# A change to a kernel

A Trainium2 kernel in raw Bass for eight cores. Each change is traced through the code before it is run; then its result is given, and at the end why.

## The inputs

From the reference program:

~~~python
kernel_name = 'mk_seq_postln_d1_jaxref_1024_cd1a77'
~~~

The reference program's inputs, by name, type and shape, before any split over the cores:

~~~text
L0_attn_x: float32 [16, 2048, 1024]
L0_attn_w_qkv: float32 [1024, 3072]
L0_attn_w_out: float32 [2048, 1024]
L0_attn_alpha: float32 [16]
L0_attn_beta: float32 [16]
L0_ffn_w_gate: int32 [3072, 1024]
L0_ffn_w_up: int32 [3072, 1024]
L0_ffn_w_down: int32 [1024, 3072]
~~~

## The kernel

This version passes the check below. Parts that the changes do not touch are left out, as marked.

~~~python
import numpy as np
import ml_dtypes
from contextlib import ExitStack
import concourse.bass as bass
import concourse.mybir as mybir
from concourse.bass_utils import run_bass_kernel_spmd
F32 = mybir.dt.float32
BF16 = mybir.dt.bfloat16
I32 = mybir.dt.int32
AF = mybir.ActivationFunctionType
OP = mybir.AluOpType
NCORE = 8
SEQ = 2
T = 2048
DM = 1024
NH = 16
ST = 512
NST = T // ST
NCH = ST // 128
NJ = DM // 128
NU = 3072 // 128
NCK = NU // 2
NPR = NJ // 2
NSG = SEQ * NST
NR = 14
NR0 = 8
NHELD = 3
W_STEPS = 2 * NJ
N_STEPS = NU
NSTEP = NSG * W_STEPS + (NSG - 1) * N_STEPS
S127_2 = float(np.float32(1.0) / (np.float32(127.0) * np.float32(127.0)))
INV_EPS = 1.0e6
CV = {
# ... lines 34 to 40 left out
PE_PRO = ("k0 q0 v0 k1 den0.0 den0.1 q1 v1 tx0 tx1 tx2 tx3 k2 hk0 den1.0 den1.1 "
# ... lines 42 to 45 left out
PE_CY = ("k0 w0 v0 w1 q0 n0.0 den0.0 n0.1 den0.1 k1 n1.0 n1.1 v1 q1 "
# ... lines 47 to 49 left out
ACT_PRO = ("ek0 eq0 ek1 rc0.0 rc0.1 eq1 ex0 ex1 ex2 ex3 ek2 rc1.0 rc1.1 xk0 "
# ... lines 51 to 55 left out
ACT_CY = ("ek0 sqa0 eq0 sqa1 rc0.0 rc0.1 ek1 sqb0 eq1 sqb1 "
# ... lines 57 to 59 left out
DVE_PRO = ("kphi0 sk0.0 sk0.1 qphi0 dr0.0 dr0.1 kv0 sv0.0 sv0.1 stc0 nu0.0 "
# ... lines 61 to 73 left out
DVE_CY = ("kphi0 sk0.0 sk0.1 z0.0 z0.1 z0.2 z0.3 kv0 sv0.0 sv0.1 z1.0 z1.1 "
# ... lines 75 to 82 left out
PE_END = ("w0 w1 n0.0 n0.1 n1.0 n1.1 g0 g1 g2 g3 g4 g5 g6 g7 g8 g9 g10 g11 "
          "g12 g13 g14 g15 g16 g17 g18 g19 g20 g21 g22 g23 f0 f1 f2 f3")
ACT_END = ("sqa0 sqa1 s0 s1 sqb0 s2 sqb1 s3 s4 s5 s6 s7 s8 s9 s10 s11 s12 s13 "
           "s14 s15 s16 s17 s18 s19 s20 s21 s22 s23 fsq0 fsq1 fsq2 fsq3")
DVE_END = ("z0.0 z0.1 z0.2 z0.3 z1.0 z1.1 nma0 z1.2 z1.3 nma1 y0 y1 r0.0 r0.1 "
# ... lines 88 to 91 left out
FROM_NEXT = ("k", "v", "q", "den", "ek", "eq", "rc", "kphi", "sk", "kv", "sv",
             "qphi", "dr", "stc", "nu", "of", "wp", "tx",
             "ex")
HELD = ("hk", "hv", "hq", "xk", "xv", "xq")
W_PARTS = {"wa": range(0, 4), "wb": range(4, 6), "wc": range(6, NJ)}
FROM_LAST = ("n", "r", "nmb", "sqb", "o")
def steps(pro, first, cyc, end):
    for cy in range(-1, NSG):
        order = pro if cy < 0 else first if cy == 0 else cyc
        for tok in (order if cy + 1 < NSG else end).split():
            kind = tok.rstrip("0123456789.")
            nums = tok[len(kind):].split(".")
            sg = cy
            if kind in FROM_NEXT:
                sg = cy + 1
            elif kind in FROM_LAST:
                sg = cy - 1
            elif kind in HELD:
                sg = 1
            if 0 <= sg < NSG:
                yield kind, sg, int(nums[0]), int(nums[-1])
def w_step(sg, h2, j):
    return (0 if sg == 0 else W_STEPS + 40 * (sg - 1)) + h2 * NJ + j
def n_step(sg, h2, m):
    return W_STEPS + 40 * sg + (W_STEPS if sg + 1 < NSG else 0) + h2 * NCK + m
def ring_source(n):
    if n < W_STEPS:
        return "w", 0, n // NJ, n % NJ
    sg, r = divmod(n - W_STEPS, 40)
    if sg + 1 < NSG:
        if r < W_STEPS:
            return "w", sg + 1, r // NJ, r % NJ
        r -= W_STEPS
    return "n", sg, r // NCK, r % NCK
def g_last(m):
    return 0
def u_last(m):
    return 0
def d_last(i):
    return 1 if i % 3 == 2 else 0
def gu_cast(kind, M):
    last = g_last if kind == "g" else u_last
    return M // NCK <= last(M % NCK)
def gu_stored(kind, M):
    last = g_last if kind == "g" else u_last
    return M // NCK == last(M % NCK)
def is_cast(n):
    kind, sg, h2, i = ring_source(n)
    return sg == 0 if kind == "w" else sg <= d_last(h2 * NCK + i)
def is_stored(n):
    kind, sg, h2, i = ring_source(n)
    return sg == (0 if kind == "w" else d_last(h2 * NCK + i))
def ring_slot(n):
    return n % NR0 if n < W_STEPS else (n - W_STEPS) % NR
def ring_last(n):
    if n < W_STEPS + NR0:
        return n - NR0
    return n - NR if n >= W_STEPS + NR else -1
def ring_next(n):
    return n + NR0 if n < W_STEPS else n + NR
def ring_loads(n):
    return 16 * sum(is_cast(k) == is_cast(n) and ring_slot(k) == ring_slot(n)
                    for k in range(n + 1))
def held(idx):
    return NPR <= idx < NPR + NHELD
def held_no(t, a):
    return 3 * a + "kvq".index(t)
def live(idx):
    return idx - min(max(idx - NPR, 0), NHELD)
def early(M):
    return 3 <= M < 6
def early_no(kind, M):
    return M - 3 + (3 if kind == "u" else 0)
def gu_before(M):
    return M - 6 if 6 <= M < 9 else M - 3
def gu_loads(kind, M):
    return 16 * sum(gu_cast(kind, k) == gu_cast(kind, M) and not early(k)
                    for k in range(M % 3, M + 1, 3))
def gu_stores(kind, M):
    return 16 * sum(gu_stored(kind, k) and not early(k)
                    for k in range(M % 3, M + 1, 3))
def ring_stores(n):
    return 16 * sum(is_stored(k) and ring_slot(k) == ring_slot(n)
                    for k in range(n + 1))
def build_nc():
    nc = bass.Bass("TRN2", target_bir_lowering=False,
                   dynamic_dma_scratch_size=8192)
    x_in = nc.dram_tensor("x", [SEQ, T, DM], F32, kind="ExternalInput").ap()
    wq_in = nc.dram_tensor("wq", [12, 128, 2048], F32,
                           kind="ExternalInput").ap()
    wo_in = nc.dram_tensor("wo", [W_STEPS, 128, 1024], F32,
                           kind="ExternalInput").ap()
    wg_in = nc.dram_tensor("wg", [NCK, 128, 2048], I32,
                           kind="ExternalInput").ap()
    wu_in = nc.dram_tensor("wu", [NCK, 128, 2048], I32,
                           kind="ExternalInput").ap()
    wd_in = nc.dram_tensor("wd", [N_STEPS, 128, 1024], I32,
                           kind="ExternalInput").ap()
    ab_in = nc.dram_tensor("ab", [1, 2 * NH], F32, kind="ExternalInput").ap()
    cv_in = nc.dram_tensor("cv", [128, 8], F32, kind="ExternalInput").ap()
    ident_in = nc.dram_tensor("ident", [128, 128], BF16,
                              kind="ExternalInput").ap()
    bones_in = nc.dram_tensor("bones", [128, 128], BF16,
                              kind="ExternalInput").ap()
    ones1_in = nc.dram_tensor("ones1", [1, 128], F32, kind="ExternalInput").ap()
    out_d = nc.dram_tensor("out", [SEQ, T, DM], F32, kind="ExternalOutput").ap()
    wq_s = nc.dram_tensor("wq_s", [12, 128, 2048], BF16, kind="Internal").ap()
    wg_s = nc.dram_tensor("wg_s", [NCK, 128, 2048], BF16, kind="Internal").ap()
    wu_s = nc.dram_tensor("wu_s", [NCK, 128, 2048], BF16, kind="Internal").ap()
    wo_s = nc.dram_tensor("wo_s", [W_STEPS, 128, 1024], BF16,
                          kind="Internal").ap()
    wd_s = nc.dram_tensor("wd_s", [N_STEPS, 128, 1024], BF16,
                          kind="Internal").ap()
    ctx = ExitStack()
    e = ctx.enter_context
    def sb(name, cols, dt, parts=128):
        return e(nc.sbuf_tensor(name, [parts, cols], dt))
    cv_sb = sb("cv_sb", 8, F32)
    bones_sb = sb("bones_sb", 128, BF16)
    ident_sb = sb("ident_sb", 128, BF16)
    ones1_sb = sb("ones1_sb", 128, F32, 1)
# ... lines 213 to 217 left out
    wq_buf = sb("wq_buf", 3 * 2048, BF16)
    wg_buf = sb("wg_buf", 3 * 2048, BF16)
    wu_buf = sb("wu_buf", 3 * 2048, BF16)
    ring = sb("ring", NR * 1024, BF16)
    xT = sb("xT", NJ * ST, BF16)
    work = sb("work", NCH * DM, F32)
    ebuf = sb("ebuf", 1024, F32)
    kphi = sb("kphi", 1024, F32)
    kvb = sb("kvb", 1024, F32)
    qb = [sb(f"qb{i}", 1024, F32) for i in range(2)]
    runs = sb("runs", 8 * ST, F32)
    denr = [sb(f"denr{i}", 1024, BF16) for i in range(2)]
    denc = [sb(f"denc{i}", 1024, F32) for i in range(2)]
    concat = sb("concat", 2 * NJ * ST, BF16)
    y1T = sb("y1T", NJ * ST, BF16)
    xy = [sb(f"xy{i}", NCH * DM, BF16) for i in range(3)]
    sgb = [sb(f"sgb{i}", ST, BF16) for i in range(4)]
    hbuf = sb("hbuf", NU * ST, BF16)
    junk = sb("junk", DM, BF16)
    stat = sb("stat", 48, F32)
    for name, (idx, val) in CV.items():
        nc.const_aps.register(F32, val, cv_sb[:, idx:idx + 1])
    A_ps = e(nc.psum_tensor("A_ps", [128, 1024], F32))
    B_ps = e(nc.psum_tensor("B_ps", [128, 1024], F32))
    C_ps = e(nc.psum_tensor("C_ps", [128, 1024], F32))
    D_ps = e(nc.psum_tensor("D_ps", [128, 1024], F32))
    def bank(c):
        return (C_ps, D_ps)[c // 2][:, (c % 2) * 512:(c % 2) * 512 + 512]
    def w_bank(sg, h2, c):
        if sg == NSG - 1 and h2 == 1:
            return f_bank(c // 2, c % 2)
        return bank(c)
    def n_bank(sg, h2, c):
        return w_bank(sg + 1, h2, c)
    def f_bank(c, h2):
        return (A_ps, B_ps, C_ps, D_ps)[c][:, h2 * 512:h2 * 512 + 512]
    def f_tile(i):
        if i < 14:
            return ring[:, i * 1024:i * 1024 + 1024]
        if i < 22:
            return runs[:, (i - 14) * 512:(i - 14) * 512 + 512].bitcast(BF16)
        return ebuf[:, (i - 22) * 512:(i - 22) * 512 + 512].bitcast(BF16)
    def ring_at(n):
        return ring[:, ring_slot(n) * 1024:ring_slot(n) * 1024 + 1024]
    def wq_home(idx, t):
        if idx == 2:
            return ring[:, NR0 * 1024 + t * 2048:NR0 * 1024 + (t + 1) * 2048]
        buf = wg_buf if idx == 0 else wu_buf if idx == 1 else wq_buf
        return buf[:, t * 2048:(t + 1) * 2048]
    def held_at(t, a):
        if a == 2:
            return wq_home(2, "kqv".index(t)).bitcast(F32)
        o = "kvq".index(t) * 2048 + a * 6144
        return hbuf[:, o:o + 2048].bitcast(F32)
    def gu_home(kind, M):
        if not early(M):
            buf = wg_buf if kind == "g" else wu_buf
            return buf[:, M % 3 * 2048:M % 3 * 2048 + 2048]
        if kind == "u" and M > 3:
            o = 6144 + (0 if M == 4 else 4096)
            return hbuf[:, o:o + 2048]
        o = (0, 4096, 6144)[M - 3] if kind == "g" else 2048
        return ring[:, o:o + 2048]
    def held_bank(n):
        if n >= 6:
            return B_ps if n == 8 else A_ps
        return (C_ps, D_ps)[n % 2]
    def t_bank(c):
        return bank(c).bitcast(BF16).rearrange("p (j t) -> p j t", j=NJ)
    def t_cols(dst, c):
        return dst.ap().rearrange("p (j t) -> p j t", j=NJ)[
            :, :, c * 128:(c + 1) * 128]
    def sem(name):
        return e(nc.semaphore(name))
    s_const = sem("s_const")
    s_x0 = [sem(f"s_x0{i}") for i in range(NCH)]
    s_xbf = [sem(f"s_xbf{i}") for i in range(NSG)]
    s_xt = sem("s_xt")
    s_yt = sem("s_yt")
    s_wq = [sem(f"s_wq{i}") for i in range(3)]
    s_wg = [sem(f"s_wg{i}") for i in range(3)]
    s_wu = [sem(f"s_wu{i}") for i in range(3)]
    s_ring = [sem(f"s_ring{i}") for i in range(NR)]
    c_wq = [sem(f"c_wq{i}") for i in range(12)]
    c_wg = [sem(f"c_wg{i}") for i in range(3)]
    c_wu = [sem(f"c_wu{i}") for i in range(3)]
    c_ring = [sem(f"c_ring{i}") for i in range(NR)]
    s_out = sem("s_out")
    s_wdl = sem("s_wdl")
    s_fin = sem("s_fin")
    st_wq = [sem(f"st_wq{i}") for i in range(12)]
    st_wg = [sem(f"st_wg{i}") for i in range(3)]
    st_wu = [sem(f"st_wu{i}") for i in range(3)]
    st_ring = [sem(f"st_ring{i}") for i in range(NR)]
    p_bc = sem("p_bc")
    p_tx = sem("p_tx")
    p_ty = sem("p_ty")
    p_k = sem("p_k")
    p_v = sem("p_v")
    p_q = sem("p_q")
    p_den = sem("p_den")
    p_held = sem("p_held")
    p_ring = sem("p_ring")
    p_g = sem("p_g")
    p_u = sem("p_u")
    p_f = sem("p_f")
    a_ex = sem("a_ex")
    a_held = sem("a_held")
    a_ey = sem("a_ey")
    a_dec = sem("a_dec")
    a_k = sem("a_k")
    a_q = sem("a_q")
    a_ln = sem("a_ln")
    a_rc = sem("a_rc")
    a_sil = sem("a_sil")
    a_sq = sem("a_sq")
    a_lnv = sem("a_lnv")
    a_rsta = sem("a_rsta")
    a_rstb = sem("a_rstb")
    v_ex = sem("v_ex")
    v_dec = sem("v_dec")
    v_dc = sem("v_dc")
    v_kphi = sem("v_kphi")
    v_kv = sem("v_kv")
    v_q = sem("v_q")
    v_scan = sem("v_scan")
    v_st = sem("v_st")
    v_dr = sem("v_dr")
    v_nu = sem("v_nu")
    v_of = sem("v_of")
    v_z = sem("v_z")
    v_add = sem("v_add")
    v_nma = sem("v_nma")
    v_nmb = sem("v_nmb")
    v_y1 = sem("v_y1")
    v_h = sem("v_h")
    v_r2 = sem("v_r2")
    v_o = sem("v_o")
    def cvap(name, parts=128):
        return cv_sb[0:parts, CV[name][0]:CV[name][0] + 1]
    def ring_landed(eng, n):
        eng.wait_ge((c_ring if is_cast(n) else s_ring)[ring_slot(n)], ring_loads(n))
    def gu_landed(eng, kind, M):
        if early(M):
            eng.wait_ge(c_wq[early_no(kind, M)], 32)
            return
        if kind == "g":
            done = c_wg if gu_cast(kind, M) else s_wg
        else:
            done = c_wu if gu_cast(kind, M) else s_wu
        eng.wait_ge(done[M % 3], gu_loads(kind, M))
    def wq_landed(eng, idx, t):
        if idx < NPR:
            eng.wait_ge(c_wq[3 * idx + t], 16)
        elif idx < 2 * NPR:
            eng.wait_ge(c_wq[9 + t], 16)
        else:
            eng.wait_ge(s_wq[t], 16 * (idx - 2 * NPR + 1))
    def wq_stored(eng, i):
        eng.wait_ge(st_wq[i], 16)
    def gu_kept(eng, kind, m):
        M = (g_last(m) if kind == "g" else u_last(m)) * NCK + m
        if early(M):
            eng.wait_ge(st_wq[early_no(kind, M)], 32)
            return
        eng.wait_ge((st_wg if kind == "g" else st_wu)[m % 3],
                    gu_stores(kind, M))
    def ring_stored(eng, n):
        if is_stored(n):
            eng.wait_ge(st_ring[ring_slot(n)], ring_stores(n))
    def wo_kept(eng, i):
        ring_stored(eng, w_step(0, i // NJ, i % NJ))
    def wd_kept(eng, i):
        ring_stored(eng, n_step(d_last(i), i // NCK, i % NCK))
    def x_t(sg):
        return xT if sg else y1T
    def two(ap):
        return ap.rearrange("p (o t) -> p o t", o=2)
    def q_twice(a, jj):
        return qb[a % 2][:, jj * 512:(jj + 1) * 512].rearrange(
            "p (o t) -> p o t", o=1).broadcast_to([128, 2, 512])
    def ks_runs(jj):
        return runs[:, jj * 2048 + 1024:jj * 2048 + 2048]
    def kv_runs(jj):
        return runs[:, jj * 2048:jj * 2048 + 1024]
    block = e(nc.Block())
    @block.sync
    def _(s):
        for dst, src in ((cv_sb, cv_in), (bones_sb, bones_in),
                         (ident_sb, ident_in), (ones1_sb, ones1_in), (ab_sb, ab_in)):
            s.dma_start(out=dst[:], in_=src).then_inc(s_const, 16)
        def store_wq(i):
            wq_landed(s, i // 3, i % 3)
            s.dma_start(out=wq_s[i], in_=wq_home(i // 3, i % 3)).then_inc(
                st_wq[i], 16)
        def store_ring(n):
            if n < NSTEP and is_stored(n):
                kind, sg, h2, i = ring_source(n)
                ring_landed(s, n)
                s.dma_start(
                    out=wo_s[h2 * NJ + i] if kind == "w" else wd_s[h2 * NCK + i],
                    in_=ring_at(n)).then_inc(st_ring[ring_slot(n)], 16)
        def x_transpose(sg):
            s.wait_ge(s_xbf[sg], 64)
            s.wait_ge(p_q, live(4 * sg))
            for c in range(NCH):
                s.dma_start(
                    out=t_cols(xT, c),
                    in_=xy[sg % 3][:, c * DM:(c + 1) * DM].rearrange(
                        "p (j f) -> p j f", j=NJ),
                    transpose=True).then_inc(s_xt, 16)
        def y1_transpose(sg):
            for c in range(NCH):
                s.wait_ge(v_y1, sg * 4 + c + 1)
                s.wait_ge(p_u, NU * sg)
                s.dma_start(
                    out=t_cols(y1T, c),
                    in_=xy[sg % 3][:, c * DM:(c + 1) * DM].rearrange(
                        "p (j f) -> p j f", j=NJ),
                    transpose=True).then_inc(s_yt, 16)
        def load_wq(idx, t):
            i = 3 * (idx % NPR) + t
            wq_stored(s, i)
            if idx == 2 * NPR:
                wq_stored(s, 9 + t)
            s.wait_ge((p_k, p_q, p_v)[t], live(idx))
            s.dma_start(out=wq_buf[:, t * 2048:(t + 1) * 2048],
                        in_=wq_s[i]).then_inc(s_wq[t], 16)
        def load_gu(M):
            sg, m = divmod(M, NCK)
            slot = M % 3
            for kind, buf, src, used, done in (
                    ("g", wg_buf, wg_s, p_g, s_wg),
                    ("u", wu_buf, wu_s, p_u, s_wu)):
                if gu_cast(kind, M):
                    continue
                gu_kept(s, kind, m)
                if gu_stored(kind, M - 3):
                    gu_kept(s, kind, (M - 3) % NCK)
                s.wait_ge(used, 2 * (M - 2))
                s.dma_start(out=buf[:, slot * 2048:(slot + 1) * 2048],
                            in_=src[m]).then_inc(done[slot], 16)
        def store_gu(kind, M):
            if M >= NSG * NCK or not gu_stored(kind, M):
                return
            st = (st_wg if kind == "g" else st_wu)[M % 3]
            if early(M):
                st = st_wq[early_no(kind, M)]
            gu_landed(s, kind, M)
            s.dma_start(out=(wg_s if kind == "g" else wu_s)[M % NCK],
                        in_=gu_home(kind, M)).then_inc(st, 16)
        def load_ring(n):
            if n >= NSTEP or is_cast(n):
                return
            kind, sg, h2, i = ring_source(n)
            i += h2 * (NJ if kind == "w" else NCK)
            if kind == "w":
                wo_kept(s, i)
            else:
                wd_kept(s, i)
            if ring_last(n) >= 0:
                s.wait_ge(p_ring, ring_last(n) + 1)
                ring_stored(s, ring_last(n))
            else:
                s.wait_ge(v_kv, NPR + NHELD)
                s.wait_ge(a_q, NPR + NHELD)
            if W_STEPS <= n < W_STEPS + NR0:
                kind2, M = (("g", 3), ("u", 3), ("g", 4), ("g", 5))[
                    (n - W_STEPS) // 2]
                s.wait_ge(p_g if kind2 == "g" else p_u, 2 * M + 2)
                gu_kept(s, kind2, M)
            s.dma_start(out=ring_at(n), in_=(wo_s if kind == "w" else wd_s)[i]
                        ).then_inc(s_ring[ring_slot(n)], 16)
        def load_f(i):
            if i == 0:
                s.wait_ge(p_ring, NSTEP)
            elif i == 14:
                s.wait_ge(v_of, 2 * NPR * NSG)
            elif i == 22:
                s.wait_ge(v_q, NPR * NSG)
            wd_kept(s, i)
            s.dma_start(out=f_tile(i), in_=wd_s[i]).then_inc(s_wdl, 16)
        def store_last(c):
            r0 = (NST - 1) * ST + c * 128
            s.wait_ge(v_o, 4 * (NSG - 1) + c + 1)
            s.dma_start(out=out_d[SEQ - 1, r0:r0 + 128, :],
                        in_=work[:, c * DM:(c + 1) * DM]).then_inc(s_fin, 16)
        for i in range(12):
            store_wq(i)
        for n in range(NR0):
            store_ring(n)
        for M in (0, 2, 1):
            store_gu("g", M)
        for M in (0, 2, 1):
            store_gu("u", M)
        for kind, sg, a, b in steps("", PE_C0, PE_CY, PE_END):
            if kind in ("k", "v", "q"):
                idx = sg * NPR + a
                if idx + 1 < NPR * NSG:
                    load_wq(idx + 1, "kqv".index(kind))
                if kind == "q" and a == NPR - 1 and sg + 1 < NSG:
                    x_transpose(sg + 1)
            elif kind == "hk":
                for n in range(NR0, NR0 + 4):
                    store_ring(n)
            elif kind == "hv":
                for n in range(NR0 + 4, 2 * NR0):
                    store_ring(n)
            elif kind == "w" and sg:
                for j in range(NJ):
                    store_ring(w_step(sg, a, j) + 6)
                    load_ring(ring_next(w_step(sg, a, j)))
            elif kind == "n":
                for m in range(6 * b, 6 * b + 6):
                    store_ring(n_step(sg, a, m) + 6)
                    load_ring(ring_next(n_step(sg, a, m)))
                if a == 0 and b == 0 and sg + 1 < NSG:
                    y1_transpose(sg + 1)
            elif kind == "g" and a % 2 == 1:
                m = a // 2
                if sg == 0 and m == 0:
                    store_gu("u", 4)
                    store_gu("g", 3)
                    store_gu("u", 3)
                elif sg == 0 and m == 1:
                    store_gu("g", 4)
                    store_gu("g", 5)
                    store_gu("u", 5)
                elif sg == 0 and (m < 5 or 8 <= m < 11):
                    store_gu("g", m + (4 if m < 5 else 1))
                    store_gu("u", m + (4 if m < 5 else 1))
                if sg == 0 and m == 6:
                    for n in range(W_STEPS, W_STEPS + NR):
                        load_ring(n)
                M = sg * NCK + m + 3
                if M < NSG * NCK:
                    load_gu(M)
                if sg == NSG - 1 and a < 16:
                    for i in range(3):
                        load_f(m * 3 + i)
            elif kind == "f":
                store_last(a)
        s.wait_ge(s_fin, 64)
    @block.gpsimd
    def _(g):
        def cast_x(sg):
            sq, st = divmod(sg, NST)
            if sg >= 3:
                g.wait_ge(v_r2, 8 * (sg - 2))
            for c in range(NCH):
                r0 = st * ST + c * 128
                g.dma_start(out=xy[sg % 3][:, c * DM:(c + 1) * DM],
                            in_=x_in[sq, r0:r0 + 128, :]).then_inc(
                                s_xbf[sg], 16)
        def cast_x0():
            for c in range(NCH):
                g.dma_start(out=xy[0][:, c * DM:(c + 1) * DM],
                            in_=x_in[0, c * 128:c * 128 + 128, :]).then_inc(
                                s_x0[c], 16)
        def cast_wq(i):
            g.dma_start(out=wq_home(i // 3, i % 3),
                        in_=wq_in[i]).then_inc(c_wq[i], 16)
        def cast_gu(kind, M):
            if M >= NSG * NCK or not gu_cast(kind, M):
                return
            slot = M % 3
            buf, src, used, done = ((wg_buf, wg_in, p_g, c_wg) if kind == "g"
                                    else (wu_buf, wu_in, p_u, c_wu))
            if M >= 3:
                g.wait_ge(used, 2 * (gu_before(M) + 1))
                if gu_stored(kind, gu_before(M)):
                    gu_kept(g, kind, gu_before(M) % NCK)
            else:
                a = 0 if kind == "g" else 1
                g.wait_ge((p_k, p_q, p_v)[M], a + 1)
                g.wait_ge(p_held, held_no("kqv"[M], a) + 1)
                wq_stored(g, 3 * a + M)
            g.dma_start(out=buf[:, slot * 2048:(slot + 1) * 2048],
                        in_=src[M % NCK]).then_inc(done[slot], 16)
        def cast_early(kind, M):
            if kind == "u" and M == 4:
                g.wait_ge(a_k, NPR + 2)
            elif kind == "u" and M == 5:
                g.wait_ge(a_q, NPR + 2)
            else:
                n = NJ + (2 if kind == "u" else (0, 4, 6)[M - 3])
                g.wait_ge(p_ring, n + 2)
                ring_stored(g, n)
                ring_stored(g, n + 1)
            g.dma_start(out=gu_home(kind, M),
                        in_=(wg_in if kind == "g" else wu_in)[M]).then_inc(
                            c_wq[early_no(kind, M)], 16)
        def cast_ring(n):
            if n >= NSTEP or not is_cast(n):
                return
            kind, sg, h2, i = ring_source(n)
            if ring_last(n) >= 0:
                g.wait_ge(p_ring, ring_last(n) + 1)
                ring_stored(g, ring_last(n))
            src = wo_in[h2 * NJ + i] if kind == "w" else wd_in[h2 * NCK + i]
            g.dma_start(out=ring_at(n), in_=src).then_inc(
                c_ring[ring_slot(n)], 16)
        def store_out(sg):
            sq, st = divmod(sg, NST)
            for c in range(NCH):
                r0 = st * ST + c * 128
                g.wait_ge(v_o, 4 * sg + c + 1)
                g.dma_start(out=out_d[sq, r0:r0 + 128, :],
                            in_=work[:, c * DM:(c + 1) * DM]).then_inc(
                                s_out, 16)
        cast_x0()
        for i in range(6):
            cast_wq(i)
        cast_x(1)
        for i in range(6, 12):
            cast_wq(i)
        for n in range(NR0):
            cast_ring(n)
        for M in (0, 2, 1):
            cast_gu("g", M)
        for M in (0, 2, 1):
            cast_gu("u", M)
        for n in range(NR0, NR0 + 6):
            cast_ring(n)
        for kind, sg, a, b in steps("", PE_C0, PE_CY, PE_END):
            if kind == "w":
                for j in range(6 if sg == 0 and a == 0 else 0, NJ):
                    cast_ring(ring_next(w_step(sg, a, j)))
                if sg == 0:
                    for early_kind, M in (("g", 3), ("u", 4), ("u", 3),
                                          ("g", 4), ("g", 5), ("u", 5)):
                        cast_early(early_kind, M)
                    cast_x(2)
            elif kind == "n":
                for m in range(6 * b, 6 * b + 6):
                    cast_ring(ring_next(n_step(sg, a, m)))
            elif kind == "g" and a % 2 == 1:
                m = a // 2
                M = sg * NCK + m + (6 if sg == 0 and m < 3 else 3)
                if sg or not 3 <= m < 6:
                    cast_gu("g", M)
                    cast_gu("u", M)
                if sg and a == 3:
                    store_out(sg - 1)
                    if sg + 2 < NSG:
                        cast_x(sg + 2)
        g.wait_ge(s_out, 64 * (NSG - 1))
    @block.tensor
    def _(t):
        t.wait_ge(v_dec, 1)
        t.wait_ge(s_const, 80)
        t.matmul(A_ps[:, 0:2 * NH], ones1_sb[:], dtmp_sb[:], start=True,
                 stop=True).then_inc(p_bc, 1)
        def qkv_group(sg, wts, ps):
            for sub in range(2):
                woff = sub * 1024
                for ki in range(NJ):
                    m = t.matmul(
                        ps[:, sub * 512:sub * 512 + 512],
                        wts[:, woff + ki * 128:woff + (ki + 1) * 128],
                        x_t(sg)[:, ki * ST:(ki + 1) * ST],
                        start=(ki == 0), stop=(ki == NJ - 1))
            return m
        def transposes(src, c, done):
            for j in range(NJ):
                m = t.transpose(t_bank(c)[:, j, :],
                                src[:, c * DM + j * 128:c * DM + j * 128 + 128],
                                ident_sb[:])
            m.then_inc(done, 1)
        def unit(kind, U, ps):
            wbuf = gu_home(kind, U // 2)
            woff = U % 2 * 1024
            for ki in range(NJ):
                m = t.matmul(
                    ps[:, U % 2 * 512:U % 2 * 512 + 512],
                    wbuf[:, woff + ki * 128:woff + (ki + 1) * 128],
                    y1T[:, ki * ST:(ki + 1) * ST],
                    start=(ki == 0), stop=(ki == NJ - 1))
            return m
# ... lines 697 to 700 left out
        for kind, sg, a, b in steps(PE_PRO, PE_C0, PE_CY, PE_END):
            idx = sg * NPR + a
            if kind == "k":
# ... lines 704 to 713 left out
                wq_landed(t, idx, 0)
                qkv_group(sg, wq_home(idx, 0), A_ps).then_inc(p_k, 1)
            elif kind == "v":
                if n_kv:
# ... lines 718 to 720 left out
                wq_landed(t, idx, 2)
                qkv_group(sg, wq_home(idx, 2), B_ps).then_inc(p_v, 1)
                n_kv = idx + 1
            elif kind == "q":
                t.wait_ge(a_k, idx + 1)
                wq_landed(t, idx, 1)
                qkv_group(sg, wq_home(idx, 1), A_ps).then_inc(p_q, 1)
            elif kind in ("hk", "hv", "hq"):
                n = held_no(kind[1], a)
                if n < 2:
                    t.wait_ge(a_ex, NCH)
# ... lines 732 to 737 left out
                else:
                    t.wait_ge(v_kv, n_kv)
                    t.wait_ge(a_ln, n_den)
                wq_landed(t, a, "kqv".index(kind[1]))
                qkv_group(sg, wq_home(a, "kqv".index(kind[1])),
                          held_bank(n)).then_inc(p_held, 1)
            elif kind == "den":
                t.wait_ge(v_dr, 2 * idx + b + 1)
# ... lines 746 to 757 left out
            elif kind == "tx":
                t.wait_ge(s_xbf[1], 64)
                t.wait_ge(v_ex, NCH)
                transposes(xy[1], a, p_tx)
            elif kind == "ty" and sg == 0:
                t.wait_ge(v_z, 8)
                t.wait_ge(v_y1, a + 1)
                transposes(xy[0], a, p_ty)
            elif kind in ("w", "wp") or kind in W_PARTS:
                h2, js = a, W_PARTS.get(kind, range(NJ))
                if kind == "wp":
# ... lines 769 to 771 left out
                for j in js:
                    n = w_step(sg, h2, j)
                    ring_landed(t, n)
                    if h2 == 0:
                        t.wait_ge(v_of, 8 * sg + j + 1)
                    for dec in range(2):
                        kt = dec * NJ + j
                        for c in range(NCH):
# ... lines 780 to 791 left out
                            m = t.matmul(
# ... lines 793 to 797 left out
                                stop=(j == NJ - 1 and dec == 1))
                    m.then_inc(p_ring, 1)
            elif kind == "n":
                for k in range(6 * b, 6 * b + 6):
                    n = n_step(sg, a, k)
                    ring_landed(t, n)
                    for half in range(2):
                        kt = 2 * k + half
                        for c in range(NCH):
# ... lines 807 to 814 left out
                            m = t.matmul(
# ... lines 816 to 819 left out
                                start=(kt == 0), stop=(kt == NU - 1))
                    m.then_inc(p_ring, 1)
            elif kind == "g":
                U = sg * NU + a
                M = U // 2
# ... lines 825 to 860 left out
    def _(s):
# ... lines 862 to 868 left out
        for kind, sg, a, b in steps(ACT_PRO, ACT_C0, ACT_CY, ACT_END):
# ... lines 870 to 879 left out
            elif kind in ("xk", "xv", "xq"):
                n = held_no(kind[1], a)
                s.wait_ge(p_held, n + 1)
                if n >= 6:
                    wq_stored(s, 6 + "kqv".index(kind[1]))
                s.activation(held_at(kind[1], a), held_bank(n)[:],
                             AF.Copy).then_inc(a_held, 1)
            elif kind == "ek":
                if held(idx):
                    s.wait_ge(a_held, held_no("k", a) + 1)
                else:
                    s.wait_ge(p_k, live(idx) + 1)
                k_from = held_at("k", a) if held(idx) else A_ps[:]
                if idx:
# ... lines 894 to 900 left out
            elif kind == "eq":
                if held(idx):
                    s.wait_ge(a_held, held_no("q", a) + 1)
                else:
                    s.wait_ge(p_q, live(idx) + 1)
                q_from = held_at("q", a) if held(idx) else A_ps[:]
                s.wait_ge(v_kphi, idx + 1)
# ... lines 908 to 961 left out
            elif kind == "s":
                U = sg * NU + a
# ... lines 964 to 970 left out
    def _(v):
# ... lines 972 to 988 left out
        def scans(sg, a, jj, src, dst, kd):
            j = 2 * a + jj
            for dec in range(2):
                sidx = j * 4 + kd * 2 + dec
                v.tensor_tensor_scan(
                    dst[:, dec * 512:(dec + 1) * 512],
                    dcols_sb[:, dec * 8 + j:dec * 8 + j + 1]
                    .broadcast_to([128, 512]),
                    src[:, jj * 512:(jj + 1) * 512],
                    0.0 if sg % NST == 0 else states_sb[:, sidx:sidx + 1],
                    OP.mult, OP.add).then_inc(v_scan, 1)
        n_add = 0
        for kind, sg, a, b in steps(DVE_PRO, DVE_C0, DVE_CY, DVE_END):
# ... lines 1002 to 1013 left out
            elif kind == "kv":
                v.wait_ge(v_kphi, idx + 1)
                if held(idx):
                    v.wait_ge(a_held, held_no("v", a) + 1)
                else:
                    v.wait_ge(p_v, live(idx) + 1)
                v.tensor_tensor(kvb[:], kphi[:],
                                held_at("v", a) if held(idx) else B_ps[:],
# ... lines 1022 to 1058 left out
            elif kind == "z":
                if b == 0:
                    v.wait_ge(p_ring, w_step(sg, a, NJ - 1) + 1)
                    if sg == 0:
                        for c in range(NCH):
                            v.wait_ge(s_x0[c], 16)
                    else:
                        v.wait_ge(s_xbf[sg], 64)
                    if sg > 1:
                        v.wait_ge(s_out, 64 * (sg - 1))
# ... lines 1069 to 1094 left out
            elif kind == "h":
                U = sg * NU + a
                v.wait_ge(a_sil, U + 1)
                v.wait_ge(p_u, U + 1)
                if sg == 0 and a == 12:
                    gu_kept(v, "u", 4)
                elif sg == 0 and a == 20:
                    gu_kept(v, "u", 5)
                v.tensor_tensor(hbuf[:, a * ST:(a + 1) * ST],
                                D_ps[:, U % 2 * 512:U % 2 * 512 + 512],
                                sgb[U % 4][:], OP.mult).then_inc(v_h, 1)
            elif kind == "r":
                v.wait_ge(p_ring, n_step(sg, a, NCK - 1) + 1)
                v.wait_ge(v_y1, 4 * min(sg + 2, NSG))
                o = b * DM + a * 512
# ... lines 1110 to 1158 left out
def _prep_weights(w_qkv, w_out, w_gate, w_up, w_down):
    def tile_kmaj(w, t):
        return (w[:, t * 128:(t + 1) * 128].reshape(NJ, 128, 128)
                .transpose(1, 0, 2).reshape(128, NJ * 128))
    wq = np.empty((12, 128, 2048), dtype=np.float32)
    for pr in range(NPR):
        for t, first in enumerate((8, 0, 16)):
            for sub in range(2):
                wq[3 * pr + t][:, sub * 1024:(sub + 1) * 1024] = tile_kmaj(
                    w_qkv, first + 2 * pr + sub)
    wo = np.empty((W_STEPS, 128, 1024), dtype=np.float32)
    for h2 in range(2):
        for j in range(NJ):
# ... lines 1172 to 1220 left out
def kernel(L0_attn_x, L0_attn_w_qkv, L0_attn_w_out, L0_attn_alpha,
           L0_attn_beta, L0_ffn_w_gate, L0_ffn_w_up, L0_ffn_w_down):
    in_maps = make_inputs(L0_attn_x, L0_attn_w_qkv, L0_attn_w_out,
                          L0_attn_alpha, L0_attn_beta, L0_ffn_w_gate,
                          L0_ffn_w_up, L0_ffn_w_down)
    nc = build_nc()
    res = run_bass_kernel_spmd(nc, in_maps, core_ids=list(range(NCORE)))
    out = np.concatenate(
        [np.asarray(r["out"], dtype=np.float32) for r in res.results], axis=0)
    return out.reshape(16, T, DM)
~~~

## The check

Each version is built for the chip and then run in the instruction-level simulator with its race detector on. The run must end, and the outputs must be finite and agree with the reference within bounds. A version can fail by a data race, a semaphore race, a deadlock, NaN or inf, wrong values, a read of memory that it has not written, or a refusal by the build. The simulator fills memory that was never written with NaN and refuses most reads of bytes that still belong to an earlier tile.

## Change 1, to the kernel above

~~~diff
--- before.py
+++ after.py
@@ -141,14 +141,20 @@
 def is_stored(n):
     kind, sg, h2, i = ring_source(n)
     return sg == (0 if kind == "w" else d_last(h2 * NCK + i))
+def in_gate(n):
+    return NJ <= n < 14
 def ring_slot(n):
-    return n % NR0 if n < W_STEPS else (n - W_STEPS) % NR
+    if in_gate(n):
+        return n
+    return n % 14 if n < W_STEPS else (n - W_STEPS) % NR
 def ring_last(n):
+    if n < W_STEPS:
+        return n - 14
     if n < W_STEPS + NR0:
-        return n - NR0
+        return 14 + n - W_STEPS if n < W_STEPS + 2 else n - W_STEPS
     return n - NR if n >= W_STEPS + NR else -1
 def ring_next(n):
-    return n + NR0 if n < W_STEPS else n + NR
+    return n + NR
 def ring_loads(n):
     return 16 * sum(is_cast(k) == is_cast(n) and ring_slot(k) == ring_slot(n)
                     for k in range(n + 1))
@@ -158,17 +164,17 @@
     return 3 * a + "kvq".index(t)
 def live(idx):
     return idx - min(max(idx - NPR, 0), NHELD)
-def early(M):
-    return 3 <= M < 6
+def early(kind, M):
+    return M < 3 if kind == "g" else 3 <= M < 6
 def early_no(kind, M):
-    return M - 3 + (3 if kind == "u" else 0)
-def gu_before(M):
-    return M - 6 if 6 <= M < 9 else M - 3
+    return M % 3 + (3 if kind == "u" else 0)
+def gu_before(kind, M):
+    return M - 6 if kind == "u" and 6 <= M < 9 else M - 3
 def gu_loads(kind, M):
-    return 16 * sum(gu_cast(kind, k) == gu_cast(kind, M) and not early(k)
+    return 16 * sum(gu_cast(kind, k) == gu_cast(kind, M) and not early(kind, k)
                     for k in range(M % 3, M + 1, 3))
 def gu_stores(kind, M):
-    return 16 * sum(gu_stored(kind, k) and not early(k)
+    return 16 * sum(gu_stored(kind, k) and not early(kind, k)
                     for k in range(M % 3, M + 1, 3))
 def ring_stores(n):
     return 16 * sum(is_stored(k) and ring_slot(k) == ring_slot(n)
@@ -258,6 +264,8 @@
             return runs[:, (i - 14) * 512:(i - 14) * 512 + 512].bitcast(BF16)
         return ebuf[:, (i - 22) * 512:(i - 22) * 512 + 512].bitcast(BF16)
     def ring_at(n):
+        if in_gate(n):
+            return wg_buf[:, (n - NJ) * 1024:(n - NJ) * 1024 + 1024]
         return ring[:, ring_slot(n) * 1024:ring_slot(n) * 1024 + 1024]
     def wq_home(idx, t):
         if idx == 2:
@@ -270,13 +278,13 @@
         o = "kvq".index(t) * 2048 + a * 6144
         return hbuf[:, o:o + 2048].bitcast(F32)
     def gu_home(kind, M):
-        if not early(M):
+        if not early(kind, M):
             buf = wg_buf if kind == "g" else wu_buf
             return buf[:, M % 3 * 2048:M % 3 * 2048 + 2048]
         if kind == "u" and M > 3:
             o = 6144 + (0 if M == 4 else 4096)
             return hbuf[:, o:o + 2048]
-        o = (0, 4096, 6144)[M - 3] if kind == "g" else 2048
+        o = 2048 * (M + 1) if kind == "g" else 0
         return ring[:, o:o + 2048]
     def held_bank(n):
         if n >= 6:
@@ -358,7 +366,7 @@
     def ring_landed(eng, n):
         eng.wait_ge((c_ring if is_cast(n) else s_ring)[ring_slot(n)], ring_loads(n))
     def gu_landed(eng, kind, M):
-        if early(M):
+        if early(kind, M):
             eng.wait_ge(c_wq[early_no(kind, M)], 32)
             return
         if kind == "g":
@@ -377,7 +385,7 @@
         eng.wait_ge(st_wq[i], 16)
     def gu_kept(eng, kind, m):
         M = (g_last(m) if kind == "g" else u_last(m)) * NCK + m
-        if early(M):
+        if early(kind, M):
             eng.wait_ge(st_wq[early_no(kind, M)], 32)
             return
         eng.wait_ge((st_wg if kind == "g" else st_wu)[m % 3],
@@ -461,7 +469,7 @@
             if M >= NSG * NCK or not gu_stored(kind, M):
                 return
             st = (st_wg if kind == "g" else st_wu)[M % 3]
-            if early(M):
+            if early(kind, M):
                 st = st_wq[early_no(kind, M)]
             gu_landed(s, kind, M)
             s.dma_start(out=(wg_s if kind == "g" else wu_s)[M % NCK],
@@ -482,7 +490,7 @@
                 s.wait_ge(v_kv, NPR + NHELD)
                 s.wait_ge(a_q, NPR + NHELD)
             if W_STEPS <= n < W_STEPS + NR0:
-                kind2, M = (("g", 3), ("u", 3), ("g", 4), ("g", 5))[
+                kind2, M = (("u", 3), ("g", 0), ("g", 1), ("g", 2))[
                     (n - W_STEPS) // 2]
                 s.wait_ge(p_g if kind2 == "g" else p_u, 2 * M + 2)
                 gu_kept(s, kind2, M)
@@ -502,12 +510,11 @@
             s.wait_ge(v_o, 4 * (NSG - 1) + c + 1)
             s.dma_start(out=out_d[SEQ - 1, r0:r0 + 128, :],
                         in_=work[:, c * DM:(c + 1) * DM]).then_inc(s_fin, 16)
+        s.wait_ge(s_xbf[1], 64)
         for i in range(12):
             store_wq(i)
-        for n in range(NR0):
+        for n in range(14):
             store_ring(n)
-        for M in (0, 2, 1):
-            store_gu("g", M)
         for M in (0, 2, 1):
             store_gu("u", M)
         for kind, sg, a, b in steps("", PE_C0, PE_CY, PE_END):
@@ -518,11 +525,10 @@
                 if kind == "q" and a == NPR - 1 and sg + 1 < NSG:
                     x_transpose(sg + 1)
             elif kind == "hk":
-                for n in range(NR0, NR0 + 4):
+                for n in range(14, W_STEPS):
                     store_ring(n)
-            elif kind == "hv":
-                for n in range(NR0 + 4, 2 * NR0):
-                    store_ring(n)
+                for M in range(3):
+                    store_gu("g", M)
             elif kind == "w" and sg:
                 for j in range(NJ):
                     store_ring(w_step(sg, a, j) + 6)
@@ -538,11 +544,11 @@
                 if sg == 0 and m == 0:
                     store_gu("u", 4)
                     store_gu("g", 3)
+                    store_gu("g", 4)
+                elif sg == 0 and m == 1:
+                    store_gu("u", 5)
+                    store_gu("g", 5)
                     store_gu("u", 3)
-                elif sg == 0 and m == 1:
-                    store_gu("g", 4)
-                    store_gu("g", 5)
-                    store_gu("u", 5)
                 elif sg == 0 and (m < 5 or 8 <= m < 11):
                     store_gu("g", m + (4 if m < 5 else 1))
                     store_gu("u", m + (4 if m < 5 else 1))
@@ -584,14 +590,19 @@
             buf, src, used, done = ((wg_buf, wg_in, p_g, c_wg) if kind == "g"
                                     else (wu_buf, wu_in, p_u, c_wu))
             if M >= 3:
-                g.wait_ge(used, 2 * (gu_before(M) + 1))
-                if gu_stored(kind, gu_before(M)):
-                    gu_kept(g, kind, gu_before(M) % NCK)
+                if kind == "g" and M < 6:
+                    n = NJ + 2 * (M - 3)
+                    g.wait_ge(p_ring, n + 2)
+                    ring_stored(g, n)
+                    ring_stored(g, n + 1)
+                else:
+                    g.wait_ge(used, 2 * (gu_before(kind, M) + 1))
+                    if gu_stored(kind, gu_before(kind, M)):
+                        gu_kept(g, kind, gu_before(kind, M) % NCK)
             else:
-                a = 0 if kind == "g" else 1
-                g.wait_ge((p_k, p_q, p_v)[M], a + 1)
-                g.wait_ge(p_held, held_no("kqv"[M], a) + 1)
-                wq_stored(g, 3 * a + M)
+                g.wait_ge((p_k, p_q, p_v)[M], 2)
+                g.wait_ge(p_held, held_no("kqv"[M], 1) + 1)
+                wq_stored(g, 3 + M)
             g.dma_start(out=buf[:, slot * 2048:(slot + 1) * 2048],
                         in_=src[M % NCK]).then_inc(done[slot], 16)
         def cast_early(kind, M):
@@ -600,7 +611,7 @@
             elif kind == "u" and M == 5:
                 g.wait_ge(a_q, NPR + 2)
             else:
-                n = NJ + (2 if kind == "u" else (0, 4, 6)[M - 3])
+                n = 14 if kind == "u" else 2 * (M + 1)
                 g.wait_ge(p_ring, n + 2)
                 ring_stored(g, n)
                 ring_stored(g, n + 1)
@@ -611,7 +622,12 @@
             if n >= NSTEP or not is_cast(n):
                 return
             kind, sg, h2, i = ring_source(n)
-            if ring_last(n) >= 0:
+            if in_gate(n):
+                t = (n - NJ) // 2
+                g.wait_ge((p_k, p_q, p_v)[t], 1)
+                g.wait_ge(p_held, held_no("kqv"[t], 0) + 1)
+                wq_stored(g, t)
+            elif ring_last(n) >= 0:
                 g.wait_ge(p_ring, ring_last(n) + 1)
                 ring_stored(g, ring_last(n))
             src = wo_in[h2 * NJ + i] if kind == "w" else wd_in[h2 * NCK + i]
@@ -631,30 +647,37 @@
         cast_x(1)
         for i in range(6, 12):
             cast_wq(i)
-        for n in range(NR0):
+        for n in (0, 1, 2, 3, 4, 5, 6, 7, 8, 9, 12, 13, 10, 11):
             cast_ring(n)
         for M in (0, 2, 1):
-            cast_gu("g", M)
-        for M in (0, 2, 1):
             cast_gu("u", M)
-        for n in range(NR0, NR0 + 6):
+        for n in (14, 15):
             cast_ring(n)
+        for M in range(3):
+            cast_early("g", M)
         for kind, sg, a, b in steps("", PE_C0, PE_CY, PE_END):
             if kind == "w":
-                for j in range(6 if sg == 0 and a == 0 else 0, NJ):
-                    cast_ring(ring_next(w_step(sg, a, j)))
                 if sg == 0:
-                    for early_kind, M in (("g", 3), ("u", 4), ("u", 3),
-                                          ("g", 4), ("g", 5), ("u", 5)):
-                        cast_early(early_kind, M)
+                    cast_early("u", 4)
+                    for M in range(3, 6):
+                        cast_gu("g", M)
+                    cast_early("u", 3)
+                    cast_early("u", 5)
                     cast_x(2)
+                else:
+                    for j in range(NJ):
+                        cast_ring(ring_next(w_step(sg, a, j)))
             elif kind == "n":
                 for m in range(6 * b, 6 * b + 6):
                     cast_ring(ring_next(n_step(sg, a, m)))
             elif kind == "g" and a % 2 == 1:
                 m = a // 2
-                M = sg * NCK + m + (6 if sg == 0 and m < 3 else 3)
-                if sg or not 3 <= m < 6:
+                M = sg * NCK + m + 3
+                if sg == 0 and m < 3:
+                    cast_gu("u", m + 6)
+                elif sg == 0 and m < 6:
+                    cast_gu("g", M)
+                else:
                     cast_gu("g", M)
                     cast_gu("u", M)
                 if sg and a == 3:
~~~

### Trace

1. Hunks in diff order.
- `in_gate(n)` is 8..13. `ring_slot`, `ring_last` and `ring_next` change for n < 24: slots of `c_ring`, `s_ring`, `st_ring`.
- `early(kind, M)` becomes g 0..2 and u 3..5; `early_no`, `gu_before`, `gu_loads` and `gu_stores` follow.
- `ring_at` puts steps 8..13 in `wg_buf`; `gu_home` puts g 0..2 at ring columns 2048, 4096, 6144 and u3 at 0.
- `gu_landed`, `gu_kept`, `store_gu`: the new argument only.
- `load_ring`: guard list for n = 16..23.
- Sync: a wait on `s_xbf[1]`, stores 0..13 first, the `hk` branch stores 14, 15 and g 0..2, the `hv` branch goes, the m = 0 and m = 1 stores are reordered.
- GpSimd: `cast_gu`, `cast_early`, `cast_ring` waits; the order of the prologue, of the `w` branch and of the `g` branch.

2. Ring arithmetic. Slots: n 0..7 give 0..7, 8..13 give 8..13, 14 and 15 give 0 and 1, 16..29 give 0..13. `ring_last`: 14→0, 15→1, 16→14, 17→15, 18→2, 23→7, 24..29→-1, 30→16. Each predecessor matches the slot's last ring owner. For 24..29 the ring columns 8192..14335 last held `held_at(t, 2)`, covered by `s.wait_ge(v_kv, NPR + NHELD)` and the `a_q` wait. `ring_next` for n ≥ 16 is unchanged.

3. Steps 8..13 in `wg_buf`. Columns (n-8)*1024: 8 and 9 fill third 0 (k weights of pair 0), 10 and 11 third 1 (q), 12 and 13 third 2 (v). The earlier readers are PE k0/q0/v0, PE hk0/hq0/hv0 and the store. Waits for n = 8: `p_k` ≥ 1, `p_held` ≥ 1, `st_wq[0]` ≥ 16. For n = 10: `p_q` ≥ 1, `p_held` ≥ 3, `st_wq[1]`. For n = 12: `p_v` ≥ 1, `p_held` ≥ 2, `st_wq[2]`. The cast order 8, 9, 12, 13, 10, 11 follows hk, hv, hq. All readers are covered.

4. Next owner of `wg_buf`: g 3..5. `cast_gu` uses n = 8, 10, 12: `p_ring` ≥ 10, 12, 14 and both stores of each pair. The slot M%3 is 0, 1, 2, the same bytes. `p_ring` is incremented by the matmul that ends the step, and the skill page on the tensor engine says matmuls complete in program order, so the count is sound.

5. Ring 0..7 after w0. Steps 14 and 15 overwrite slots 0 and 1 after `p_ring` ≥ 1, 2 and `st_ring[0]`, `st_ring[1]` ≥ 16. g0 takes columns 2048..4095 (slots 2, 3) after `p_ring` ≥ 4, g1 after 6, g2 after 8, each with two `ring_stored` waits. The end is 8192, where `wq_home(2)` begins, so there is no overlap. u3 takes slots 0 and 1 with n = 14: `p_ring` ≥ 16 and `st_ring[0]`, `st_ring[1]` ≥ 32.

6. Release of those bytes in `load_ring`: 16, 17 → u3 (`p_u` ≥ 8); 18, 19 → g0 (`p_g` ≥ 2); 20, 21 → g1 (4); 22, 23 → g2 (6), each with `gu_kept`. The table agrees with `gu_home`.

7. Can a reused semaphore be met by the wrong increments? `c_wq[0..2]` reach 32 through g 0..2. The waits at 16 are sync's store and PE's k0/hk0; cast 8 waits for `p_held`, and g0 is issued later on the same queue. `st_wq[0]` at 16 is awaited on GpSimd before g0 is cast, and g0's store waits for that cast at `c_wq[0]` ≥ 32. For u, `cast_gu` waits `wq_stored(g, 3 + M)` first. This closes.

8. `c_ring[8]`: n = 8 gives 16. The next cast in slot 8 is n = 38 (`n` step 6 of group 0), `ring_loads` = 32, issued after `p_ring` ≥ 25. `st_ring[8]` is 16 after n = 8, awaited by GpSimd before g3 is cast, well before 38. Slot 0: stores 0 and 14 give 32; cast 14 first sees 16. A wait at 16 for `wo_kept(0)` in `load_ring(16)` comes after those. No mixing of counts.

9. Gate counts: `gu_loads("g", 3)` = 16, M = 6: 32, M = 9: 48; M = 0 is excluded because its increment goes to `c_wq[0]`. `gu_stores` likewise. `load_gu(12)` needs `gu_kept(g, 0)`: `st_wq[0]` ≥ 32, then g9 kept, then `p_g` ≥ 20. Its `early("g", 12)` is False, so the `s_wg` count starts at 16. Consistent.

10. Later casts. GpSimd at m = 0..2 casts u 6..8 (`gu_before` 0..2); at m = 3..5 casts g 6..8 with predecessors 3..5: `p_g` ≥ 8, 10, 12 and g 3..5 kept. Sync stores g3 and g4 at m = 0 and g5 at m = 1. Then sync blocks at m = 2 on g6, whose cast waits for PE unit 7. Does PE need sync for unit 7? Gate 3 and u3 come from GpSimd, so no. g8 needs `p_g` ≥ 12, and PE's inputs up to M = 5 are all cast already. No cycle. `h` at a = 12 and 20 needs u4 and u5 kept, stored at m = 0 and 1.

11. Prologue deadlock test. Sync now waits for `s_xbf[1]`; `cast_x(1)` has no wait, so that ends. Stores 8..13 wait for casts needing `p_k`, `p_held` ≤ 3 and `st_wq[0..2]`, already issued. The u stores wait for `p_held` ≤ 6 as before. GpSimd's 14, 15 and g 0..2 need `p_ring` ≤ 8 and stores 0..7, issued before the loop.

12. The `PE_C0` line is partly left out. The old `w` branch both cast 14, 15 only at a = 0 and called `cast_early` on every group-0 `w`; a second call would repeat increments, so exactly one `w`, w0, stands there and w1 is in parts. Thus steps 0..7 are read without the later casts.

13. `hk` branch: stores 14, 15 need `p_ring` ≥ 1, 2, g 0..2 need `p_ring` ≥ 4, 6, 8. Removing `hv` removes only stores 12..15, moved earlier or into `hk`. `x_transpose(2)` waits for `cast_x(2)`, which follows u3, which needs stores 14, 15. The old order had the same need through both branches, so `hk` precedes that `q`.

14. GpSimd's `w` branch now waits on `a_k` ≥ 6 (u4) before g3. Could ACT's ek of index 5 stand behind silu of unit 6? `ACT_C0` is left out. The old order already held u3 and g4 behind the same wait, so only a narrow placement would break it; the printed lines show no such cycle.

15. Hidden matmul lines 793..797 are assumed to read through `ring_at`, as stores and casts do; hidden callers of `early` are not seen. The added code brings no new tensor, and the DMA shapes are equal.

16. Every rehomed byte range has its reader and store waits. The riskiest new access is the cast of g 3..5 over steps 8..13, closed by `g.wait_ge(p_ring, n + 2)` with the two `ring_stored` calls. What remains is the unseen token order. The forecast is a pass.

Verdict before the run: it passes the check (chance of passing: 83 in 100).

### Result

The version passed the check. It also gave the right result on a Trainium2 chip.

## Why change 1 passed

A near version failed with a data race:

~~~text
RaceCondition: Single-core race (core 0)
READ(ring) without proper synchronization with prior op WRITE(ring) that updates c_ring8 to 32, but this READ only waited on c_ring8 >= 16. Both are SDMA packets (numbered per (queue, engine) ring, over the whole run, in the order their producers registered them): prior is packets on SWDGE queue 0 (qPoolDynamic) engines 0,1,2,3,4,5,6,7,8,9,10,11,12,13,14,15 (#70 on engine 0); current is packets on HWDGE queue of SP (qSPDynamicHW) engines 0,1,2,3,4,5,6,7,8,9,10,11,12,13,14,15 (#93 on engine 0): different DMA queues, and nothing but a waited semaphore orders packets across queues. Remedy: wait t [cut]
[cut]
~~~

From that version to this one:

~~~diff
--- before.py
+++ after.py
@@ -158,5 +158,5 @@
 def ring_loads(n):
     return 16 * sum(is_cast(k) == is_cast(n) and ring_slot(k) == ring_slot(n)
-                    for k in range(n + 1) if in_gate(k) == in_gate(n))
+                    for k in range(n + 1))
 def held(idx):
     return NPR <= idx < NPR + NHELD
@@ -179,5 +179,5 @@
 def ring_stores(n):
     return 16 * sum(is_stored(k) and ring_slot(k) == ring_slot(n)
-                    for k in range(n + 1) if in_gate(k) == in_gate(n))
+                    for k in range(n + 1))
 def build_nc():
     nc = bass.Bass("TRN2", target_bir_lowering=False,
~~~

It could most easily have broken in the semaphore counts of slots 8 to 13. `ring_at` moves steps 8..13 into `wg_buf`, but `ring_slot` now returns `n` for them, so their casts and stores add to `c_ring[8..13]` and `st_ring[8..13]`, the same semaphores that ring slots 8..13 use later. The bytes differ; the counters are shared.

In slot 8 the cast of step 8 brings `c_ring[8]` to 16. Step 24 is a plain load and counts in `s_ring`. Step 38, a group-0 `n` step, is the next cast and brings `c_ring[8]` to 32. The passing `ring_loads` sums over `for k in range(n + 1)`, so step 38 waits for 32.

The near version added `if in_gate(k) == in_gate(n)`. That drops step 8 and gives 16, which step 8 had already met. Its message says exactly this: a write "that updates c_ring8 to 32", while the SP read "only waited on c_ring8 >= 16". The read is likely `store_ring(38)`, since `d_last(6)` is 0; the message names no step. The same filter in `ring_stores` would let step 8's store meet the wait for step 38's; that half alone is not run.

The rule is in the code and the message: as long as nothing clears or lowers the semaphore, a threshold must count every earlier increment of its semaphore, wherever the data lies.

The trace in hindsight. Step 8 decided it: `c_ring[8]` is 16 after step 8, and step 38 has `ring_loads` 32 after `p_ring` ≥ 25. Those are the two numbers of the near version's message. Step 16 ranked the cast of g 3..5 as riskiest, while the near version broke at the counts of step 8.

A statement is false: step 12 says that `PE_C0` is partly left out, but no part of it is printed. Recounted and right: the slots and predecessors of step 2, the waits of steps 3 to 6, the gate counts of step 9.

Steps 12 and 13 infer the `PE_C0` order, step 14 the `ACT_C0` order, and step 15 assumes that hidden matmuls read through `ring_at`. The pass on the simulator and the reported right result on the chip settle those doubts for this version.

To carry over. When a change moves some steps of a ring to another buffer but counts them on slot semaphores that later steps use, recompute the next wait on each slot: as long as nothing clears or lowers the semaphore in between, its threshold must still include the moved steps' increments.
